# A change to a kernel

A Trainium2 kernel in raw Bass. Each change is traced through the code before it is run; then its result is given, and at the end why.

## The inputs

From the reference program:

~~~python
kernel_name = 'mk_seq_postln_d1_jaxref_r4_cf3726'
_drawn_inputs = setup_inputs
def setup_inputs(seed: int=0):
    np.random.seed(seed)
    _w = jnp.asarray
    def _L0_attn_setup():
        import jax, jax.numpy as jnp
        import numpy as np
        import math
        D_MODEL = 256
        N_HEADS = 16
        D_HEAD = D_MODEL // N_HEADS
        key = jax.random.key(seed)
        k1, k2, k3 = jax.random.split(key, 3)
        x = jax.random.normal(k1, (4, 512, D_MODEL), dtype=jnp.float32)
        s = 1.0 / math.sqrt(D_MODEL)
        W_qkv = jax.random.uniform(k2, (3 * D_MODEL, D_MODEL), jnp.float32, -s, s)
        W_proj = jax.random.uniform(k3, (D_MODEL, D_MODEL), jnp.float32, -s, s)
        return {'x': x, 'W_qkv': W_qkv, 'W_proj': W_proj}
    _L0_attn_in = _L0_attn_setup()
    def _L0_ffn_setup():
        import jax, jax.numpy as jnp
        import numpy as np
        DIM = 256
        HIDDEN = 768
        SCALE = 1.0 / 127.0
        def _dequant(w_int, dtype):
            return w_int.astype(dtype) * jnp.asarray(SCALE, dtype)
        key = jax.random.key(seed)
        k_x, k_g, k_u, k_d = jax.random.split(key, 4)
        x = jax.random.normal(k_x, (4, 512, DIM), dtype=jnp.float32)
        w_gate = jax.random.randint(k_g, (HIDDEN, DIM), -127, 128, dtype=jnp.int32)
        w_up = jax.random.randint(k_u, (HIDDEN, DIM), -127, 128, dtype=jnp.int32)
        w_down = jax.random.randint(k_d, (DIM, HIDDEN), -127, 128, dtype=jnp.int32)
        return {'x': x, 'w_gate': w_gate, 'w_up': w_up, 'w_down': w_down}
    _L0_ffn_in = _L0_ffn_setup()
    _d = {'L0_attn_x': _L0_attn_in['x'], 'L0_attn_W_qkv': _L0_attn_in['W_qkv'], 'L0_attn_W_proj': _L0_attn_in['W_proj'], 'L0_ffn_w_gate': _L0_ffn_in['w_gate'], 'L0_ffn_w_up': _L0_ffn_in['w_up'], 'L0_ffn_w_down': _L0_ffn_in['w_down']}
    _x0 = _d['L0_attn_x']
    _d['L0_attn_x'] = jax.random.normal(jax.random.fold_in(jax.random.key(seed), 1), (8, 1024, 256), dtype=_x0.dtype)
    del _x0
    return _d
def setup_inputs(seed=0):
    import zlib
    import numpy as np
    out = dict(_drawn_inputs(seed))
    spreads = {}
    factors = {}
    for name, (base, spread) in spreads.items():
        noise = np.random.default_rng([zlib.crc32(name.encode()), seed]).standard_normal(out[name].shape)
        drawn = base * np.exp(spread * noise) if base else spread * noise
        out[name] = jnp.asarray(drawn.astype(out[name].dtype))
    for name, factor in factors.items():
        out[name] = (out[name] * factor).astype(out[name].dtype)
    return out
~~~

## The kernel

This version passes the check below. Parts that the changes do not touch are left out, as marked.

~~~python
from contextlib import ExitStack
import concourse.bass as bass
from concourse import mybir
F32 = mybir.dt.float32
BF16 = mybir.dt.bfloat16
F16 = mybir.dt.float16
I32 = mybir.dt.int32
ALU = mybir.AluOpType
ACT = mybir.ActivationFunctionType
AX = mybir.AxisListType
RING = 3
def attention_order(groups, slots, diagonal, units, weights):
# ... lines 13 to 21 stand in the diff
    ns, nu, hg = len(slots), len(units), 4
    mx = nu
    pe = act = dve = pool = o_free = 0
# ... lines 25 to 39 stand in the diff
            could.append((max(bank[banks % 3], rows[st // hg // ns]), "st"))
        if pv in ready:
            could.append((max(ready[pv], o_free if slots[pv % ns][1] == 0 else 0), "pv"))
        best = None
        for avail, kind in could:
# ... lines 45 to 55 left out
        _, start, what = best
# ... lines 57 to 74 left out
        if what == "mT":
# ... lines 76 to 80 left out
            turned, banks = turned + 1, banks + 1
        elif what == "max":
            g, u = divmod(mx, nu)
            cols, masked, heads = units[u]
# ... lines 85 to 88 left out
            mx, pairs = mx + 1, pairs + 1
# ... lines 90 to 92 left out
        elif what == "wt":
# ... lines 94 to 97 left out
            turned_w, pairs = turned_w + 1, pairs + 1
        elif what == "pv":
            pe += PV[0] + slots[pv % ns][2] * PV[1]
            pv_end[pv] = pe
            g, s = divmod(pv, ns)
            order.append(("pv", g, s))
            pv += 1
            if s == ns - 1 or slots[s + 1][0] != slots[s][0]:
# ... lines 106 to 119 stand in the diff
    P = 128
    B, T, D = x.shape
    HID = w_gate.shape[0]
    H = 16
    DH = D // H
    NTOK = B * T
    CH = 512
    NCH = NTOK // CH
    TILES = CH // P
    KC = D // P
    HC = HID // P
    QT = T // P
    HG = 4
    NG = H // HG
    GROUPS = B * NG
# ... lines 135 to 139 left out
    PAIRS = [(HI, HI), (HI, LO), (LO, HI)]
# ... lines 141 to 146 left out
    HQ = QT // 2
    slots = [(0, kt, HQ - kt) for kt in range(HQ)]
# ... lines 149 to 158 left out
    NU = len(max_units)
    def unit_cols(unit):
        return min(QT // 2, unit[1] + 1 - QT // 2 * unit[2])
    def on_diagonal(unit):
        return unit[1] // (QT // 2) == unit[2]
    HALF_END = [HQ - 1, NS - 1]
    xf = x.rearrange("b t d -> (b t) d")
    of = out.rearrange("b t d -> (b t) d")
    x_tiles = xf.rearrange("(c p) d -> p c d", p=P)
# ... lines 168 to 176 stand in the diff
        def sem(name):
            return ctx.enter_context(nc.semaphore(name))
        ps = ctx.enter_context(nc.psum_tensor("ps", [P, 8, 512], F32))
        ident = sb("ident", [P, P], F32)
# ... lines 181 to 202 left out
        x1_hi_rows = sb("x1_hi_rows", [P, TILES, D], F16)
        x1_lo_rows = sb("x1_lo_rows", [P, TILES, D], F16)
        x1_hi = sb("x1_hi", [P, KC, CH], F16)
        x1_lo = sb("x1_lo", [P, KC, CH], F16)
        x_rows = [x1_hi_rows, x1_lo_rows]
# ... lines 208 to 213 stand in the diff
        wdown_b = sb("wdown_b", [P, KC, HID], BF16)
        x1 = [sb(f"x1_{i}", [P, TILES, D], F32) for i in range(2)]
        stats = sb("stats", [P, 2, TILES, 6], F32)
        mean_var = sb("mean_var", [P, 2, TILES, 2], F32)
        var_eps = sb("var_eps", [P, 2, TILES], F32)
        rstd = sb("rstd", [P, 2, TILES], F32)
        with ExitStack() as early:
            def sb_early(name, shape, dt):
                return early.enter_context(nc.sbuf_tensor(name, shape, dt))
# ... lines 223 to 226 left out
        with ExitStack() as middle:
            def sb_middle(name, shape, dt):
                return middle.enter_context(nc.sbuf_tensor(name, shape, dt))
            q_stack = [sb_middle(f"q_stack{i}", [P, HG // 2, T], F16) for i in range(4)]
            v_flat = [sb_middle(f"v_flat{i}", [P, QT, HG * DH], F32) for i in range(2)]
            k_stack = [sb_middle(f"k_stack{i}", [P, HG // 2, T], F16) for i in range(4)]
            unit_rows = sb_middle("unit_rows", [2, HG // 2, T], F16)
            v_ones = [sb_middle(f"v_ones{i}", [P, QT, HG, 32], F32) for i in range(2)]
            probs = [sb_middle(f"probs{i}", [P, HG, CH], F32) for i in range(RING)]
# ... lines 236 to 246 stand in the diff
        h_lo = sb("h_lo", [P, HC, CH], F16)
        z_sb = [sb(f"z_sb{i}", [P, TILES, D], F32) for i in range(2)]
        w_loaded = {n: sem(f"w_loaded_{n}") for n in ("qkv", "proj", "gate", "up", "down")}
# ... lines 250 to 281 left out
        s_ready = sem("s_ready")
        s_free = sem("s_free")
# ... lines 284 to 286 left out
        max_rows_loaded = sem("max_rows_loaded")
        st_ready = sem("st_ready")
        exp_done = sem("exp_done")
# ... lines 290 to 300 stand in the diff
        rstd_done = [sem("rstd1_done"), sem("rstd2_done")]
        x1_ready = sem("x1_ready")
        x1_hi_split = sem("x1_hi_split")
        x1_lo_split = sem("x1_lo_split")
        x1t_ready = [sem("x1t_hi_ready"), sem("x1t_lo_ready")]
        x1_done = [sem("x1_hi_done"), sem("x1_lo_done")]
# ... lines 307 to 324 left out
        for kc in range(KC):
# ... lines 326 to 328 left out
        for kc in range(KC):
# ... lines 330 to 335 left out
        for hc in range(0, HC, 2):
# ... lines 337 to 341 left out
        late_units = [u for u in units if u[0] != "qkv"]
# ... lines 343 to 349 left out
        def tile_cols(t):
            return slice(t * P, (t + 1) * P)
# ... lines 352 to 368 stand in the diff
        def qkv_bank(c, n):
            return 4 + (6 * c + n) % 4
        BANK_USES = GROUPS * (NE + 1)
        block = ctx.enter_context(nc.Block())
        @block.sync
        def _(sp):
            sp.dma_start(wqkv_n[:], w_qkv.rearrange("(r p) d -> p r d", p=P)).then_inc(w_loaded["qkv"], 16)
            for c in range(4):
                sp.dma_start(x_sb[c][:], x_tiles[:, c * TILES:(c + 1) * TILES, :]).then_inc(x_loaded[c], 16)
            sp.dma_start(wproj_n[:], w_proj.rearrange("(r p) d -> p r d", p=P)).then_inc(w_loaded["proj"], 16)
            sp.dma_start(wgate_n[:], w_gate.rearrange("(r p) d -> p r d", p=P)).then_inc(w_loaded["gate"], 16)
            sp.dma_start(wup_n[:], w_up.rearrange("(r p) d -> p r d", p=P)).then_inc(w_loaded["up"], 16)
            sp.dma_start(wdown_n[:], w_down.rearrange("(r p) d -> p r d", p=P)).then_inc(w_loaded["down"], 16)
            def load_stacks(n, blocks=range(len(PAIRS))):
                b, g = divmod(n, NG)
                for r in blocks:
                    pair = PAIRS[r]
                    for which, stack in ((0, q_stack), (1, k_stack)):
                        src = qk_dram[which, pair[which], g * HG * DH:(g + 1) * HG * DH, b * T:(b + 1) * T]
                        by_side = src.rearrange("(p i r) t -> i r p t", p=HG // 2, i=2)
                        for i in range(2):
                            row = i * SIDE + r * DH
                            sp.dma_start(stack[g][row:row + DH, :, :], by_side[i]).then_inc(stack_loaded[g], 16)
# ... lines 392 to 411 left out
            def chunk_a(c):
                if c + 4 < NCH:
                    sp.wait_ge(x_lo_split, c + 1)
                    sp.dma_start(x_sb[c % 4][:], x_tiles[:, (c + 4) * TILES:(c + 5) * TILES, :]
                                 ).then_inc(x_loaded[c % 4], 16)
                for m in range(4):
                    sp.wait_ge(qk_bank_free, 4 * c + 4 + m + 1)
# ... lines 419 to 425 left out
                sp.wait_ge(v_copied[0], c + 2)
                sp.wait_ge(v_copied[1], c + 2)
                sp.dma_start(v_tiles[:, c * TILES:(c + 1) * TILES, :], v_sb[c % 2][:]).then_inc(v_stored[c % 2], 16)
            def load_max_rows(n):
                sp.wait_ge(exp_done, 3 + bank_use["mT", n] + 1)
                for part in range(2):
                    for i in range(2):
                        row = i * SIDE + ROWS + part
                        sp.dma_start(q_stack[n % NG][row:row + 1, :, :].rearrange("r p (t c) -> r (p t) c", c=P),
                                     max_rows[part * NM + i * HG // 2 * QT:part * NM + (i + 1) * HG // 2 * QT, :]
# ... lines 436 to 458 stand in the diff
                    if step[1] == 0:
                        for par in range(2):
                            for m in range(4):
                                sp.wait_ge(parts_stored[par][m], 16 * (NCH // 2 + 1))
                            sp.wait_ge(v_stored[par], 16 * (NCH // 2 + 1))
                    sp.wait_ge(pv_done, RING + NS * (step[1] + 1))
                    load_stacks(step[1] + NG)
# ... lines 466 to 473 stand in the diff
            def store_out(c, par):
                sp.wait_ge(out_ready, c + 1)
                sp.dma_start(out_tiles[:, bass.ds(c * TILES, TILES), :], z_sb[par][:]).then_inc(out_stored[par], 16)
# ... lines 477 to 482 stand in the diff
            load_behind(NCH - 3, 1)
            for c in range(NCH - 4, NCH):
                store_out(c, c % 2)
            for par in range(2):
                sp.wait_ge(out_stored[par], 16 * (NCH // 2 + 1))
        @block.gpsimd
        def _(pool):
            pool.memset(ident[:], 0.0).then_inc(consts_ready, 1)
# ... lines 491 to 499 left out
            pool.tensor_copy(ident_bf[:], ident[:]).then_inc(consts_ready, 1)
            pool.tensor_copy(ident_f16[:], ident[:]).then_inc(consts_ready, 1)
# ... lines 502 to 521 left out
            for i in range(2):
                pool.memset(v_ones[i][:, :, :, DH:32], 1.0).then_inc(preset, 1)
# ... lines 524 to 534 left out
            def expand_v(n):
# ... lines 536 to 538 left out
                pool.tensor_copy(v_ones[n % 2][:, :, :, 0:DH],
                                 v_flat[n % 2][:].rearrange("p t (j d) -> p t j d", j=HG)).then_inc(v_expanded, 1)
            def mask(n, s):
                pool.wait_ge(exp_done, 3 + bank_use["st", n, s, HG - 1] + 1)
# ... lines 543 to 554 stand in the diff
                            inverse_deviation(0, ln1_step, 0)
            pool.sem_inc(h_lo_done, 3)
            def chunk_c(c, has_prev, has_next):
                for hc in range(HC):
                    if hc == 2 and has_next:
                        inverse_deviation(0, ln1_step, c + 1)
# ... lines 561 to 566 stand in the diff
            for c in range(1, NCH - 1):
                chunk_c(c, True, True)
            chunk_c(NCH - 1, True, False)
            inverse_deviation(1, ln2_step, NCH - 1)
        @block.scalar
        def _(act):
            act.sem_inc(xt_copied[0], 1)
            act.sem_inc(v_copied[0], 1)
            act.sem_inc(v_copied[1], 1)
            for m in range(4):
                for par in range(2):
                    act.sem_inc(parts_stored[par][m], 16)
# ... lines 579 to 598 left out
            def chunk_a(c):
# ... lines 600 to 608 left out
                for k in range(2):
                    act.wait_ge(v_ready, 2 * c + 4 + k + 1)
                    act.copy(v_sb[c % 2][:, 2 * k:2 * k + 2, :].rearrange("p t d -> p (t d)"),
                             ps[:, qkv_bank(c, 4 + k), :]).then_inc(v_copied[k], 1)
# ... lines 613 to 618 left out
            split_x_hi(1)
            for c in range(NCH):
# ... lines 621 to 626 stand in the diff
            scale_of_batch = act.alloc_register("scale_of_batch")
            act.wait_ge(scale_ready, B)
            def exponential(step):
                _, n, s, j = step
                w = slots[s][2] * P
                use = bank_use[step]
                act.wait_ge(st_ready, HG * (NS * n + s) + j + 1)
                if j == 0:
                    act.wait_ge(pv_done, NS * n + s + 1)
                act.activation(probs[(NS * n + s) % RING][:, j, 0:w], ps[:, 4 + use % 3, 0:w], ACT.Exp,
# ... lines 637 to 648 stand in the diff
                        act.reg_load(scale_of_batch, exp_scale[0:1, step[1] // NG:step[1] // NG + 1].bitcast(I32))
                    exponential(step)
                elif step[0] == "oC":
                    copy_o(*step[1:])
                elif step[0] == "mT":
# ... lines 654 to 661 stand in the diff
            def x1_high(c):
                act.wait_ge(x1t_ready[0], c + 1)
                act.copy(x1_hi[:], bank_f16(0)).then_inc(x1_done[0], 1)
            def chunk_c(c, par, has_next):
                for hc in range(HC + 1):
                    if hc < HC:
                        act.wait_ge(gate_ready, HC * c + hc + 1)
                        act.wait_ge(h_done, HC * c + hc + 1)
                        act.activation(silu[hc % 2][:], ps[:, 4 + 2 * (hc % 2), :], ACT.Silu,
                                       scale=W_SCALE).then_inc(silu_done, 1)
                    if hc == HC - 1 and has_next:
                        split_x1(c + 1, 1 - par)
                    if hc >= 1:
                        if hc == 1:
                            act.wait_ge(down_ready, 2 * c + 2)
                        act.wait_ge(h_done, HC * c + 2 + hc)
# ... lines 678 to 689 stand in the diff
        @block.vector
        def _(dve):
# ... lines 692 to 699 left out
            dve.sem_inc(xt_copied[1], 1)
            dve.sem_inc(qk_bank_free, 4)
            dve.sem_inc(s_free, 2)
            for par in range(2):
                dve.sem_inc(v_stored[par], 16)
            def split_x_lo(c):
# ... lines 706 to 708 left out
                dve.scalar_tensor_tensor(out=x_rows[LO][:], in0=x_sb[c % 4][:], scalar=x_scale[:, c // 2:c // 2 + 1],
                                         in1=x_rows[HI][:], op0=ALU.mult, op1=ALU.subtract).then_inc(x_lo_split, 1)
# ... lines 711 to 743 left out
            def row_maxima(step):
                use = pair_use[step]
                p, qt, half = unit = max_units[step[2]]
# ... lines 747 to 794 left out
            dve.tensor_scalar(w_scale[:], w_scale[:], 2.0, None, ALU.mult).then_inc(w_scale_step, 1)
# ... lines 796 to 802 left out
            split_w_lo(3)
            x_maximum(2)
# ... lines 805 to 831 stand in the diff
                                         in1=x_sb[par][:, 2 * k:2 * k + 2, :].rearrange("p t d -> p (t d)"),
                                         op0=ALU.mult, op1=ALU.add).then_inc(y_done, 1)
            def ln_stats(ln, step, c, buf, tiles):
                for t in tiles:
                    last = dve.bn_stats(stats[:, ln, t, :], buf[:, t, :])
                if TILES - 1 in tiles:
                    last.then_inc(step, 1)
            def ln_variance(ln, step, c):
                dve.wait_ge(step, 3 * c + 1)
                dve.sem_inc(dve_passed, 1)
                for t in range(TILES):
                    last = dve.bn_aggr(mean_var[:, ln, t, :], stats[:, ln, t, :])
                last.then_inc(step, 1)
                dve.wait_ge(step, 3 * c + 2)
                dve.tensor_scalar(var_eps[:, ln, :], mean_var[:, ln, :, 1], EPS, None, ALU.add).then_inc(step, 1)
            def ln_apply(ln, c, buf, done):
                dve.wait_ge(rstd_done[ln], c + 1)
                for t in range(TILES):
                    last = dve.tensor_scalar(buf[:, t, :], buf[:, t, :], mean_var[:, ln, t, 0:1],
                                             rstd[:, ln, t:t + 1], ALU.subtract, ALU.mult)
                last.then_inc(done, 1)
            for step in order:
                if step[0] == "max":
# ... lines 855 to 869 stand in the diff
                    ln_stats(0, ln1_step, 0, x1[0], range(TILES))
                    ln_variance(0, ln1_step, 0)
                    ln_apply(0, 0, x1[0], x1_ready)
            dve.sem_inc(h_done, 2)
            dve.sem_inc(z_done, 2)
            for par in range(2):
                dve.sem_inc(out_stored[par], 16)
            def z_banks(c, i, par):
                for k in range(2):
# ... lines 879 to 881 left out
                    dve.scalar_tensor_tensor(out=z_sb[par][:, 2 * k:2 * k + 2, :].rearrange("p t d -> p (t d)"),
                                             in0=ps[:, 2 + k, :], scalar=2.0 * W_SCALE,
                                             in1=x1[par][:, 2 * k:2 * k + 2, :].rearrange("p t d -> p (t d)"),
                                             op0=ALU.mult, op1=ALU.add).then_inc(z_done, 1)
# ... lines 886 to 888 left out
            def x1_low(c):
                dve.wait_ge(x1t_ready[1], c + 1)
                dve.tensor_copy(x1_lo[:], bank_f16(1)).then_inc(x1_done[1], 1)
            def hidden(c, hc):
                dve.wait_ge(silu_done, HC * c + hc + 1)
                dve.wait_ge(up_ready, HC * c + hc + 1)
# ... lines 895 to 901 stand in the diff
                hidden(c, 0)
                if has_next:
                    y_bank(n, ni, npar, 0)
                    y_bank(n, ni, npar, 1)
                hidden(c, 1)
                if has_next:
                    dve.wait_ge(y_done, 2 * n + 2)
                    ln_stats(0, ln1_step, n, x1[npar], range(TILES))
                    ln_variance(0, ln1_step, n)
                hidden(c, 2)
                hidden(c, 3)
                if has_next:
                    ln_apply(0, n, x1[npar], x1_ready)
                hidden(c, 4)
                hidden(c, 5)
                if has_next:
                    split_x1(n, npar)
                if has_prev:
                    dve.wait_ge(z_done, 2 * c + 2)
                    ln_stats(1, ln2_step, c - 1, z_sb[npar], range(TILES))
                    ln_variance(1, ln2_step, c - 1)
                if has_next:
# ... lines 924 to 940 stand in the diff
            ln_variance(1, ln2_step, NCH - 1)
            ln_apply(1, NCH - 1, z_sb[1], out_ready)
        @block.tensor
        def _(pe):
            def turn_weights(unit, b, ready):
                name, tiles, dst = unit
                for n, tile in enumerate(tiles):
                    last = pe.transpose(unit_bank(unit, b)[:, tile_cols(n)], tile,
                                        ident_bf[:] if name in casts else ident[:])
                last.then_inc(ready, 1)
# ... lines 951 to 954 left out
            pe.sem_inc(v_ready, 4)
            def turn_x(c):
                for part, split in ((HI, x_hi_split), (LO, x_lo_split)):
                    pe.wait_ge(split, c + 1)
                    pe.wait_ge(xt_copied[part], c + 1)
                    for kc in range(KC):
                        for t in range(TILES):
                            last = pe.transpose(bank_f16(part)[:, kc, tile_cols(t)],
# ... lines 963 to 970 left out
            def queries_or_keys(c, m):
                wait_for_bank(c, m)
                for kc in range(KC):
                    for w, part in ((HI, HI), (HI, LO), (LO, HI)):
                        last = pe.matmul(ps[:, qkv_bank(c, m), :], wqkv_t[w][:, kc, m * P:(m + 1) * P], x_t[c % 2][part][:, kc, :],
# ... lines 976 to 978 left out
            def scores_for_max(step):
                use = pair_use[step]
# ... lines 981 to 986 left out
                for p, c0 in ((0, 0), (1, CH // 2)) if p is None else ((p, 0),):
                    for i in range(2):
                        rows = slice(i * SIDE, i * SIDE + ROWS)
                        last = pe.matmul(ps[:, 2 * pair_of(use) + i, c0:c0 + w], q_stack[g][rows, p, tile_cols(qt)],
                                         k_stack[g][rows, p, half * CH:half * CH + w], start=True,
                                         stop=not on_diagonal(unit))
                    for h, cols in ((0, P), (1, SIDE)) if on_diagonal(unit) else ():
                        for i in range(2):
                            last = pe.matmul(ps[:, 2 * pair_of(use) + i, c0 + w - cols:c0 + w], one_of_half[sides[i], h, :],
                                             above[sides[i], i * SIDE:i * SIDE + cols], start=False, stop=h == 1)
                last.then_inc(s_ready, 1)
            def chunk_a(c):
# ... lines 999 to 1010 left out
                for k in range(2):
                    wait_for_bank(c, 4 + k)
                    for t in (2 * k, 2 * k + 1):
                        for kc in range(KC):
                            for part, w in ((HI, HI), (HI, LO), (LO, HI)):
                                last = pe.matmul(ps[:, qkv_bank(c, 4 + k), (t % 2) * D:(t % 2 + 1) * D],
# ... lines 1017 to 1039 left out
            def scores(step):
                _, n, s, j = step
                use = bank_use[step]
                half, kt, w = slots[s]
# ... lines 1044 to 1046 left out
                pe.wait_ge(exp_done, use + 1)
# ... lines 1048 to 1050 left out
                pe.matmul(ps[:, 4 + use % 3, 0:w * P], k_stack[n % NG][rows, p, tile_cols(kt)],
                          q_stack[n % NG][rows, p, q0:q0 + w * P], start=True, stop=True).then_inc(st_ready, 1)
            def values(n, s):
                half, kt, w = slots[s]
# ... lines 1055 to 1059 left out
                if kt == 0:
                    pe.wait_ge(o_copied, 1 + 2 * n + half)
                if s in diagonal:
                    pe.wait_ge(masked, ND * n + diagonal.index(s) + 1)
                else:
                    pe.wait_ge(exp_done, 3 + bank_use["st", n, s, HG - 1] + 1)
                for j in range(HG):
# ... lines 1067 to 1082 stand in the diff
                pe.wait_ge(w_loaded[name], 16)
                if name in casts:
# ... lines 1085 to 1105 stand in the diff
            for step in order:
                if step[0] == "st":
                    scores(step)
                elif step[0] == "pv":
                    values(*step[1:])
                elif step[0] == "max":
                    scores_for_max(step)
                elif step[0] == "mT":
# ... lines 1114 to 1125 stand in the diff
            pe.wait_ge(o_copied, 1 + 2 * GROUPS)
            pe.sem_inc(down_ready, 2)
            def turn_x1(c, part):
                rows, split = ((x1_hi_rows, x1_hi_split), (x1_lo_rows, x1_lo_split))[part]
                pe.wait_ge(split, c + 1)
                for kc in range(KC):
                    for t in range(TILES):
# ... lines 1133 to 1139 stand in the diff
                    if hc == 1 and has_next:
                        pe.wait_ge(z_done, 2 * c + 2)
                        project(c + 1)
                    pe.wait_ge(h_done, HC * c + hc + 1)
                    for w, bank, ready in ((wgate_t, 4, gate_ready), (wup_t, 5, up_ready)):
                        for kc in range(KC):
                            for part in (x1_hi, x1_lo):
                                last = pe.matmul(ps[:, bank + 2 * (hc % 2), :], w[:, kc, hc * P:(hc + 1) * P], part[:, kc, :],
                                                 start=kc == 0 and part is x1_hi, stop=kc == KC - 1 and part is x1_lo)
                        last.then_inc(ready, 1)
                if has_next:
                    pe.wait_ge(y_done, 2 * c + 4)
# ... lines 1152 to 1159 stand in the diff
                            last = pe.matmul(ps[:, 2 + t // 2, (t % 2) * D:(t % 2 + 1) * D], part[:, hc, tile_cols(t)],
                                             wdown_t[:, hc, :], start=hc == 0 and part is h_hi and t % 2 == 0,
                                             stop=hc == HC - 1 and part is h_lo, skip_group_check=True)
                        if hc == HC - 1 and t % 2:
# ... lines 1164 to 1176 stand in the diff
    import concourse.bacc as _bacc
    from concourse import mybir as _mybir
    from concourse.bass_utils import run_bass_kernel_spmd as _run
    nc = _bacc.Bacc("TRN2", target_bir_lowering=False, num_devices=1)
    arrays, args = {}, []
    for name in _INS:
        a = _np.ascontiguousarray(inputs[name])
        arrays[f"in_{name}"] = a
        args.append(nc.dram_tensor(f"in_{name}", a.shape, _mybir.dt.from_np(a.dtype), kind="ExternalInput").ap())
# ... lines 1186 to 1189 left out
~~~

## The check

Each version is built for the chip and then run in the instruction-level simulator with its race detector on. The run must end, and the outputs must be finite and agree with the reference within bounds. A version can fail by a data race, a semaphore race, a deadlock, NaN or inf, wrong values, a read of memory that it has not written, or a refusal by the build. The simulator fills memory that was never written with NaN and refuses most reads of bytes that still belong to an earlier tile.

## Change 1, to the kernel above

~~~diff
--- before.py
+++ after.py
@@ -13,9 +13,9 @@
     COLS, ISSUE = 54, 8
     EXP, EXP_END, PE_ACT, ACT_PE = (60, 107), 110, 200, 50
     MAX, MAX_END, PE_DVE, DVE_PE = (65, 134), 85, 200, 58
-    MASKS, PV, TURN = 90, (145, 214), 440
+    MASKS, PV = 90, (145, 214)
     CAUSAL, ACT_POOL, POOL_PE = 594, 200, 100
-    COPY, COPY_ROWS, SPLIT, NORMALISE = 478, 170, 800, 650
+    COPY, COPY_ROWS, SPLIT = 478, 170, 800
     ROWS_MOVED, WEIGHT = 2700, (350, 450)
     KEEP_ACT, KEEP_DVE, KEEP_PV, KEEP_TURN, FULL, WHOLE = 1000, 1000, 600, 500, 3000, 20000
     LAG_MAX, GROUPS_AHEAD = 1.5, 2
@@ -25,15 +25,13 @@
     half_free, bank, pair = [0, 0], [0, 0, 0], [0, 0]
     banks = pairs = st = pv = turned = turned_w = 0
     rows, parts, ready, pv_end = {}, {0: 0}, {}, {}
-    order, turns = [], []
-    while pv < groups * ns or turns:
+    order = []
+    while pv < groups * ns or turned_w < weights:
         could = []
         if turned in parts:
             could.append((max(bank[banks % 3], parts[turned]), "mT"))
         if mx == groups * nu and turned_w < weights:
             could.append((pair[pairs % 2], "wt"))
-        if turns and (turns[0][:2] != (groups - 2, 1) or turned_w == weights):
-            could.append((max(turns[0][2], pair[pairs % 2]), "oT"))
         if mx < groups * nu and mx // nu <= pv // ns + GROUPS_AHEAD:
             could.append((pair[pairs % 2], "max"))
         if st < groups * ns * hg and st // hg < pv + RING and st // hg // ns in rows:
@@ -106,14 +104,6 @@
                 act = max(act, pe + PE_ACT) + COPY
                 o_free = act + EXP_END + ACT_PE
                 order.append(("oC", g, slots[s][0]))
-                turns.append((g, slots[s][0], o_free))
-        else:
-            g, half, _ = turns.pop(0)
-            pe += TURN
-            dve = max(dve, pe + PE_DVE) + NORMALISE
-            pair[pairs % 2] = dve + MAX_END + DVE_PE
-            pairs += 1
-            order.append(("oT", g, half))
         half_free = [pe, pe]
     return order
 def block_kernel(nc, x, w_qkv, w_proj, w_gate, w_up, w_down, out):
@@ -168,9 +158,10 @@
     out_tiles = of.rearrange("(c p) d -> p c d", p=P)
     qk_dram = nc.dram_tensor("qk_parts", [2, 2, D, NTOK], F16, kind="Internal").ap()
     v_dram = nc.dram_tensor("v_rows", [NTOK, D], F32, kind="Internal").ap()
-    a_dram = nc.dram_tensor("attn_rows", [NTOK, D], F32, kind="Internal").ap()
+    a_dram = nc.dram_tensor("attn_t", [H * 32, NTOK], F32, kind="Internal").ap()
     v_tiles = v_dram.rearrange("(c p) d -> p c d", p=P)
-    a_tiles = a_dram.rearrange("(c p) d -> p c d", p=P)
+    a_heads = a_dram.rearrange("(h e) t -> h e t", e=32)
+    r_dram = nc.dram_tensor("attn_recips", [H, NTOK], F32, kind="Internal").ap()
     with ExitStack() as ctx:
         def sb(name, shape, dt):
             return ctx.enter_context(nc.sbuf_tensor(name, shape, dt))
@@ -208,6 +199,8 @@
         x_t = [[x1_hi, x1_lo], [sb("x_t_hi", [P, KC, CH], F16), sb("x_t_lo", [P, KC, CH], F16)]]
         parts = [[sb(f"parts{par}{m}", [P, 2, CH], F16) for m in range(4)] for par in range(2)]
         v_sb = [sb(f"v_sb{i}", [P, TILES, D], F32) for i in range(2)]
+        recips = [sb(f"recips{i}", [P, KC, CH], F32) for i in range(2)]
+        sums = [sb(f"sums{i}", [P, P], F32) for i in range(2)]
         wproj_n = sb("wproj_n", [P, KC, D], F32)
         wgate_b = sb("wgate_b", [P, HC, D], BF16)
         wup_b = sb("wup_b", [P, HC, D], BF16)
@@ -236,11 +229,8 @@
             row_max = sb_middle("row_max", [P, 2, 2, HG // 2, QT], F32)
             max_parts = sb_middle("max_parts", [P, 3, NM], F16)
             max_rows = sb_middle("max_rows", [3 * NM, P], F16)
-            o_sb = sb_middle("o_sb", [P, CH], F32)
-            recip = sb_middle("recip", [P, 2, HQ, HG], F32)
-            attn_sb = [sb_middle(f"attn_sb{i}", [P, HQ, HG, DH], F32) for i in range(2)]
-        a_sb = v_sb
-        a_t = sb("a_t", [P, KC, CH], F32)
+            o_sb = [sb_middle(f"o_sb{i}", [P, CH], F32) for i in range(2)]
+        a_t = [tile[:].rearrange("p t d -> p (t d)").rearrange("p (k c) -> p k c", k=KC) for tile in v_sb]
         silu = [sb(f"silu{i}", [P, CH], F32) for i in range(2)]
         h_sb = [sb(f"h_sb{i}", [P, CH], F32) for i in range(3)]
         h_hi = sb("h_hi", [P, HC, CH], F16)
@@ -290,11 +280,13 @@
         masked = sem("masked")
         pv_done = sem("pv_done")
         o_copied = sem("o_copied")
-        recip_done = sem("recip_done")
         attn_stored = [sem(f"attn_stored{i}") for i in range(2)]
         xa_loaded = [sem(f"xa_loaded{i}") for i in range(2)]
-        at_ready = sem("at_ready")
-        at_copied = [sem("at_copied_act"), sem("at_copied_dve")]
+        a_loaded = [sem(f"a_loaded{i}") for i in range(2)]
+        a_scaled = sem("a_scaled")
+        sums_loaded = [sem(f"sums_loaded{i}") for i in range(2)]
+        recip_done = sem("recip_done")
+        recip_stored = [sem(f"recip_stored{i}") for i in range(2)]
         proj_ready = sem("proj_ready")
         y_done = sem("y_done")
         ln1_step = sem("ln1_step")
@@ -352,17 +344,19 @@
         order = attention_order(GROUPS, slots, diagonal,
                                 [(unit_cols(u), on_diagonal(u), HG if u[0] is None else 2) for u in max_units],
                                 len(late_units))
-        after = order.index(("oT", GROUPS - 2, 1)) + 1
-        order.insert(after, ("aT",))
+        after = order.index(("wt", len(late_units) - 1))
         for part in range(2):
             for _ in range(2):
                 after = next(k for k in range(after + 1, len(order)) if order[k][0] == "pv")
             order.insert(after + 1, ("pj", part))
         assert order.index(("pj", 1)) < order.index(("pv", GROUPS - 1, HQ + QT // 2))
+        for b in range(B - 1):
+            for kind, half in (("rl", 0), ("rc", 1)):
+                order.insert(order.index(("oC", NG * (b + 1), half)) + 1, (kind, b))
         bank_use = {step: n for n, step in enumerate(s for s in order if s[0] in ("st", "mT"))}
         pair_use = {("max", 0, u): u for u in range(NU)}
-        pair_use.update({step: NU + n for n, step in enumerate(s for s in order if s[0] in ("max", "oT", "wt"))})
-        PAIR_USES = GROUPS * (NU + 2) + len(late_units)
+        pair_use.update({step: NU + n for n, step in enumerate(s for s in order if s[0] in ("max", "wt"))})
+        PAIR_USES = GROUPS * NU + len(late_units)
         FIRST_MAXIMA = {5 + k: (2 * k, 2 * k + 1) for k in range(NU // 2)}
         def pair_of(use):
             return 1 if use < NU else use % 2
@@ -436,23 +430,41 @@
                                      ).then_inc(max_rows_loaded, 16)
             def store_attn(n, half):
                 b, g = divmod(n, NG)
-                sp.wait_ge(s_free, 2 + pair_use["oT", n, half] + 1)
-                sp.dma_start(a_tiles[:, b * QT + half * HQ:b * QT + (half + 1) * HQ, g * HG * DH:(g + 1) * HG * DH],
-                             attn_sb[half][:].rearrange("p t j d -> p t (j d)")).then_inc(attn_stored[half], 16)
+                sp.wait_ge(o_copied, 1 + 2 * n + half + 1)
+                sp.dma_start(a_dram[g * P:(g + 1) * P, b * T + half * CH:b * T + (half + 1) * CH],
+                             o_sb[half][:]).then_inc(attn_stored[half], 16)
             for c in range(NCH):
                 chunk_a(c)
             def load_xa(c, par):
                 sp.dma_start(x_sb[par][:], x_tiles[:, bass.ds(c * TILES, TILES), :]).then_inc(xa_loaded[par], 16)
-                sp.dma_start(a_sb[par][:], a_tiles[:, bass.ds(c * TILES, TILES), :]).then_inc(xa_loaded[par], 16)
+                sp.wait_ge(recip_stored[c // 2 % 2], 16 * (c // 4 + 1))
+                for kc in range(KC):
+                    heads, cols = slice(kc * H // KC, (kc + 1) * H // KC), slice(c * CH, (c + 1) * CH)
+                    sp.dma_start(a_t[par][:, kc, :], a_heads[heads, 0:DH, cols]).then_inc(a_loaded[par], 16)
+                    sp.dma_start(recips[par][:, kc, :], r_dram[heads, cols].unsqueeze(1).to_broadcast([H // KC, DH, CH])
+                                 ).then_inc(a_loaded[par], 16)
+            def load_sums(b):
+                for half in range(2):
+                    sp.wait_ge(attn_stored[half], 16 * NG * (b + 1) + 16)
+                if b > 1:
+                    sp.wait_ge(recip_stored[b % 2], 16 * (b // 2))
+                sp.dma_start(sums[b % 2][:], a_heads[:, DH, b * T:(b + 1) * T].rearrange("h (t c) -> h t c", c=P)
+                             ).then_inc(sums_loaded[b % 2], 16)
+            def store_recips(b):
+                sp.wait_ge(recip_done, b + 1)
+                sp.dma_start(r_dram[:, b * T:(b + 1) * T].rearrange("h (t c) -> h t c", c=P), sums[b % 2][:]
+                             ).then_inc(recip_stored[b % 2], 16)
             for step in order:
                 if step[0] == "mT":
                     load_max_rows(step[1])
-                elif step[0] == "oT":
+                elif step[0] == "oC":
                     n, half = step[1:]
                     store_attn(n, half)
-                    if (n, half) == (NG, 1):
-                        for k in range(2):
-                            sp.wait_ge(attn_stored[k], 16 * (NG + 1))
+                elif step[0] == "rl":
+                    load_sums(step[1])
+                elif step[0] == "rc":
+                    store_recips(step[1])
+                    if step[1] == 1:
                         load_xa(0, 0)
                         load_xa(1, 1)
                 elif step[0] == "pv" and step[2] == NS - 1 and step[1] + NG < GROUPS:
@@ -466,8 +478,7 @@
                 elif step[0] == "pv" and step[2] == 1 and step[1] + 2 < GROUPS:
                     sp.wait_ge(v_expanded, step[1] + 1)
                     load_v(step[1] + 2)
-            for half in range(2):
-                sp.wait_ge(attn_stored[half], 16 * (GROUPS + 1))
+            load_sums(B - 1)
             def load_behind(c, par):
                 sp.wait_ge(y_done, 2 * c + 2)
                 load_xa(c + 2, par)
@@ -477,6 +488,8 @@
             load_behind(0, 0)
             for i in range(0, PAIRS_C):
                 load_behind(2 * i + 1, 1)
+                if i == 0:
+                    store_recips(B - 1)
                 store_out(2 * i, 0)
                 load_behind(2 * i + 2, 0)
                 store_out(2 * i + 1, 1)
@@ -543,12 +556,17 @@
                 tile = probs[(NS * n + s) % RING][:, :, 0:P]
                 pool.affine_select(out=tile, in_=tile, compare_op=ALU.is_ge, fill=0.0, base=0,
                                    pattern=[[0, HG], [1, P]], channel_multiplier=-1).then_inc(masked, 1)
+            def scale_attn(c):
+                pool.wait_ge(a_loaded[c % 2], 64 * (c // 2 + 1))
+                pool.tensor_tensor(a_t[c % 2], a_t[c % 2], recips[c % 2][:], ALU.mult).then_inc(a_scaled, 1)
             expand_v(0)
             for step in order:
                 if step[0] == "st" and step[3] == HG - 1 and step[2] in diagonal:
                     n, s = step[1:3]
                     mask(n, s)
                     if s == HQ - 1:
+                        if n in (3 * NG, 4 * NG):
+                            scale_attn(n // NG - 3)
                         if n < GROUPS - 1:
                             expand_v(n + 1)
                         else:
@@ -561,6 +579,8 @@
                     pool.wait_ge(h_hi_done, HC * c + hc + 1)
                     pool.tensor_tensor(h_lo[:, hc, :], h_sb[hc % 3][:], h_hi[:, hc, :],
                                        ALU.subtract).then_inc(h_lo_done, 1)
+                if c + 2 < NCH:
+                    scale_attn(c + 2)
                 if has_prev:
                     inverse_deviation(1, ln2_step, c - 1)
             chunk_c(0, False, True)
@@ -621,6 +641,8 @@
                 chunk_a(c)
             act.sem_inc(exp_done, 3)
             act.sem_inc(o_copied, 1)
+            for half in range(2):
+                act.sem_inc(attn_stored[half], 16)
             def copy_max_rows(turned, bank):
                 act.wait_ge(max_turned, turned)
                 act.copy(max_rows[:], bank_flat16(bank)[0:3 * NM, 0:P]).then_inc(exp_done, 1)
@@ -637,12 +659,8 @@
                                scale=scale_of_batch).then_inc(exp_done, 1)
             def copy_o(n, half):
                 act.wait_ge(pv_done, RING + NS * n + HALF_END[half] + 1)
-                act.wait_ge(recip_done, 2 * n + half + 1)
-                act.copy(o_sb[:], ps[:, 7, :]).then_inc(o_copied, 1)
-            def copy_at(c):
-                act.wait_ge(at_ready, 2 * c + 1)
-                act.wait_ge(proj_ready, 2 * c + 2)
-                act.copy(a_t[:, 0, :], ps[:, 0, :]).then_inc(at_copied[0], 1)
+                act.wait_ge(attn_stored[half], 16 * n + 16)
+                act.copy(o_sb[half][:], ps[:, 7, :]).then_inc(o_copied, 1)
             for step in order:
                 if step[0] == "st":
                     if step[1] % NG == 0 and step[2:] == (0, 0):
@@ -654,8 +672,6 @@
                     if step[1]:
                         act.wait_ge(max_rows_loaded, 64 * step[1])
                     copy_max_rows(step[1] + 1, 4 + bank_use[step] % 3)
-                elif step[0] == "aT":
-                    copy_at(0)
             def split_x1(c, par):
                 act.wait_ge(x1_ready, c + 1)
                 act.copy(x1_hi_rows[:], x1[par][:]).then_inc(x1_hi_split, 1)
@@ -678,12 +694,10 @@
                         act.copy(h_hi[:, hc - 1, :], h_sb[(hc - 1) % 3][:]).then_inc(h_hi_done, 1)
             split_x1(0, 0)
             x1_high(0)
-            copy_at(1)
             for i in range(0, PAIRS_LOOPED):
                 for par in range(2):
                     chunk_c(2 * i + par, par, True)
                     x1_high(2 * i + par + 1)
-                    copy_at(2 * i + par + 2)
             chunk_c(NCH - 2, 0, True)
             x1_high(NCH - 1)
             chunk_c(NCH - 1, 1, False)
@@ -805,27 +819,12 @@
             split_x_lo(1)
             for c in range(NCH):
                 chunk_a(c)
-            dve.sem_inc(recip_done, 1)
-            for half in range(2):
-                dve.sem_inc(attn_stored[half], 16)
-            def normalise(step):
-                use = pair_use[step]
-                _, n, half = step
-                turned = ps[:, 2 * (use % 2), :].rearrange("p (t j e) -> p t j e", t=HQ, j=HG)
-                dve.wait_ge(s_ready, use + 1)
-                dve.reciprocal(recip[:, half], turned[:, :, :, DH]).then_inc(recip_done, 1)
-                dve.wait_ge(recip_done, 1 + 2 * n + half + 1)
-                dve.wait_ge(attn_stored[half], 16 * n + 16)
-                dve.tensor_tensor(attn_sb[half][:], turned[:, :, :, 0:DH],
-                                  recip[:, half].unsqueeze(3).to_broadcast([P, HQ, HG, DH]),
-                                  ALU.mult).then_inc(s_free, 1)
-            def copy_at(c):
-                dve.wait_ge(at_ready, 2 * c + 2)
-                dve.wait_ge(proj_ready, 2 * c + 2)
-                dve.tensor_copy(a_t[:, 1, :], ps[:, 1, :]).then_inc(at_copied[1], 1)
+            def invert_sums(b):
+                dve.wait_ge(sums_loaded[b % 2], 16 * (b // 2 + 1))
+                dve.reciprocal(sums[b % 2][:], sums[b % 2][:]).then_inc(recip_done, 1)
             def y_bank(c, i, par, k):
                 if k == 0:
-                    dve.wait_ge(xa_loaded[par], 32 * i + 32)
+                    dve.wait_ge(xa_loaded[par], 16 * i + 16)
                 dve.wait_ge(proj_ready, 2 * c + 2 + k + 1)
                 dve.scalar_tensor_tensor(out=x1[par][:, 2 * k:2 * k + 2, :].rearrange("p t d -> p (t d)"),
                                          in0=ps[:, 2 + k, :], scalar=v_scale[:, c // 2:c // 2 + 1],
@@ -855,15 +854,14 @@
                     row_maxima(step)
                     if step[2] == NU - 1:
                         split_max(step[1])
-                elif step[0] == "oT":
-                    normalise(step)
                 elif step[0] == "wt":
                     use = pair_use[step]
                     dve.wait_ge(s_ready, use + 1)
                     dve.tensor_copy(late_units[step[1]][2],
                                     unit_bank(late_units[step[1]], 2 * (use % 2))).then_inc(s_free, 1)
-                elif step[0] == "aT":
-                    copy_at(0)
+                elif step[0] == "rc":
+                    invert_sums(step[1])
+                elif step == ("pj", 1):
                     y_bank(0, 0, 0, 0)
                     y_bank(0, 0, 0, 1)
                     dve.wait_ge(y_done, 2)
@@ -895,7 +893,7 @@
                 dve.wait_ge(h_lo_done, HC * c + hc + 1)
                 dve.scalar_tensor_tensor(out=h_sb[hc % 3][:], in0=ps[:, 5 + 2 * (hc % 2), :], scalar=0.5 * W_SCALE,
                                          in1=silu[hc % 2][:], op0=ALU.mult, op1=ALU.mult).then_inc(h_done, 1)
-            def chunk_c(c, i, par, has_prev, has_next, has_third):
+            def chunk_c(c, i, par, has_prev, has_next):
                 n, ni, npar = c + 1, i + par, 1 - par
                 if has_prev:
                     z_banks(c - 1, i + par - 1, npar)
@@ -924,17 +922,15 @@
                     x1_low(n)
                 if has_prev:
                     ln_apply(1, c - 1, z_sb[npar], out_ready)
-                if has_third:
-                    copy_at(c + 2)
             split_x1(0, 0)
             x1_low(0)
-            copy_at(1)
-            chunk_c(0, 0, 0, False, True, True)
+            chunk_c(0, 0, 0, False, True)
+            invert_sums(B - 1)
             for i in range(0, PAIRS_C):
-                chunk_c(2 * i + 1, i, 1, True, True, True)
-                chunk_c(2 * i + 2, i + 1, 0, True, True, True)
+                chunk_c(2 * i + 1, i, 1, True, True)
+                chunk_c(2 * i + 2, i + 1, 0, True, True)
             for c in range(NCH - 3, NCH):
-                chunk_c(c, c // 2, c % 2, True, c < NCH - 1, c < NCH - 2)
+                chunk_c(c, c // 2, c % 2, True, c < NCH - 1)
             z_banks(NCH - 1, PAIRS_LOOPED, 1)
             dve.wait_ge(z_done, 2 * NCH + 2)
             ln_stats(1, ln2_step, NCH - 1, z_sb[1], range(TILES))
@@ -1067,16 +1063,6 @@
                     last = pe.matmul(ps[32 * j:32 * j + 32, 7, c0:c0 + w * P], v_ones[n % 2][:, kt, j, :],
                                      probs[(NS * n + s) % RING][:, j, 0:w * P], start=kt == 0, stop=s == HALF_END[half])
                 last.then_inc(pv_done, 1)
-            def turn_o(step):
-                _, n, half = step
-                use = pair_use[step]
-                pe.wait_ge(o_copied, 1 + 2 * n + half + 1)
-                pe.wait_ge(s_free, use + 1)
-                if n == GROUPS - 1:
-                    pe.wait_ge(y_done, 2)
-                for t in range(HQ):
-                    last = pe.transpose(ps[:, 2 * (use % 2), tile_cols(t)], o_sb[:, tile_cols(t)], ident[:])
-                last.then_inc(s_ready, 1)
             def turn_late_weights(step):
                 name = late_units[step[1]][0]
                 use = pair_use[step]
@@ -1085,21 +1071,11 @@
                     pe.wait_ge(w_cast, casts[name])
                 pe.wait_ge(s_free, use + 1)
                 turn_weights(late_units[step[1]], 2 * (use % 2), s_ready)
-            def turn_attn(c, i, par, first=False):
-                pe.wait_ge(xa_loaded[par], 32 * i + 32)
-                if not first:
-                    pe.wait_ge(x1_done[0], c)
-                    pe.wait_ge(x1_done[1], c)
-                for kc in range(KC):
-                    for t in range(TILES):
-                        last = pe.transpose(ps[:, kc, tile_cols(t)], a_sb[par][:, t, kc * P:(kc + 1) * P], ident[:])
-                    last.then_inc(at_ready, 1)
             def project(c, tiles=range(TILES)):
-                pe.wait_ge(at_copied[0], c + 1)
-                pe.wait_ge(at_copied[1], c + 1)
+                pe.wait_ge(a_scaled, c + 1)
                 for t in tiles:
                     for kc in range(KC):
-                        last = pe.matmul(ps[:, 2 + t // 2, (t % 2) * D:(t % 2 + 1) * D], a_t[:, kc, tile_cols(t)],
+                        last = pe.matmul(ps[:, 2 + t // 2, (t % 2) * D:(t % 2 + 1) * D], a_t[c % 2][:, kc, tile_cols(t)],
                                          wproj_t[:, kc, :], start=kc == 0, stop=kc == KC - 1)
                     if t % 2:
                         last.then_inc(proj_ready, 1)
@@ -1114,12 +1090,9 @@
                     turn_max(step)
                 elif step[0] == "wt":
                     turn_late_weights(step)
-                elif step[0] == "oT":
-                    turn_o(step)
-                elif step[0] == "aT":
-                    pe.wait_ge(s_free, 2 + pair_use["oT", GROUPS - 2, 1] + 1)
-                    turn_attn(0, 0, 0, first=True)
                 elif step[0] == "pj":
+                    if step[1] == 0:
+                        pe.wait_ge(s_free, 2 + PAIR_USES)
                     project(0, (0, 1) if step[1] == 0 else (2, 3))
             pe.wait_ge(s_free, 2 + PAIR_USES)
             pe.wait_ge(exp_done, 3 + BANK_USES)
@@ -1133,7 +1106,7 @@
                         last = pe.transpose(bank_f16(part)[:, kc, tile_cols(t)], rows[:, t, kc * P:(kc + 1) * P],
                                             ident_f16[:])
                 last.then_inc(x1t_ready[part], 1)
-            def chunk_c(c, i, par, has_next, has_third):
+            def chunk_c(c, has_next):
                 for part in range(2):
                     pe.wait_ge(x1_done[part], c + 1)
                 for hc in range(HC):
@@ -1152,8 +1125,6 @@
                 for hc in range(HC):
                     if hc in (TURN_HI, TURN_LO) and has_next:
                         turn_x1(c + 1, (TURN_HI, TURN_LO).index(hc))
-                    if hc == 5 and has_third:
-                        turn_attn(c + 2, i + 1, par)
                     pe.wait_ge(h_lo_done, HC * c + 3 + hc + 1)
                     for t in range(TILES):
                         for part in (h_hi, h_lo):
@@ -1164,13 +1135,12 @@
                             last.then_inc(down_ready, 1)
             turn_x1(0, 0)
             turn_x1(0, 1)
-            turn_attn(1, 0, 1)
-            chunk_c(0, 0, 0, True, True)
+            chunk_c(0, True)
             for i in range(0, PAIRS_C):
-                chunk_c(2 * i + 1, i, 1, True, True)
-                chunk_c(2 * i + 2, i + 1, 0, True, True)
+                chunk_c(2 * i + 1, True)
+                chunk_c(2 * i + 2, True)
             for c in range(NCH - 3, NCH):
-                chunk_c(c, c // 2, c % 2, c < NCH - 1, c < NCH - 2)
+                chunk_c(c, c < NCH - 1)
 _INS = ["L0_attn_x", "L0_attn_W_qkv", "L0_attn_W_proj", "L0_ffn_w_gate", "L0_ffn_w_up", "L0_ffn_w_down"]
 def kernel(**inputs):
     import numpy as _np
~~~

### Trace

1. Hunks in order.
- `attention_order`: "oT" steps, `turns`, `TURN` and `NORMALISE` go; the loop ends on `pv` and `turned_w`.
- DRAM: `a_dram` becomes [512, 8192] (16 heads × 32 rows); `r_dram` [16, 8192] is new.
- SBUF: `recips` (2 × 4 KiB) and `sums` (2 × 512 B) are new; `o_sb` is doubled; `recip`, `attn_sb` and the old `a_t` go; `a_t` is now a view of `v_sb`.
- Semaphores: `a_loaded`, `a_scaled`, `sums_loaded` and `recip_stored` come; `at_ready` and `at_copied` go.
- Step list: "aT" goes; "rl" and "rc" come; "pj" follows the last "wt"; `PAIR_USES` shrinks.
- sync: `store_attn` from `o_sb`, `load_sums`, `store_recips`, four more DMAs in `load_xa`.
- gpsimd: `scale_attn`.
- scalar: initial `attn_stored` increments, a new wait in `copy_o`, no `copy_at`.
- vector: `invert_sums` replaces `normalise`; y of chunk 0 runs at ("pj", 1).
- tensor: `turn_o` and `turn_attn` go; `project` waits for `a_scaled`.

2. Sizes: x is (8, 1024, 256), so B=8, NCH=16, GROUPS=32, QT=8, HQ=4, NG=4, KC=2. Half 0 has 4 slots; the mask code and the assert fit half 1 having 8, so NS=12.

3. Layout. PSUM rows are `32 * j + e` in bank 7, and group g is stored at `a_dram[g * P:(g + 1) * P`, so row (4g+j)·32+e is head 4g+j, as `a_heads` reads it. Rows 0..15 are values; row 16 comes from the ones of `v_ones[..., DH:32]`, the row sum. `a_heads[heads, 0:DH, cols]` for kc=1 takes heads 8..15, 8·16=128 partitions in feature order kc·128+h·16+d, which `wproj_t[:, kc, :]` needs. The sums tile holds (h, t) on 16·8=128 partitions and is stored in the same order. The broadcast gives each head's reciprocal to its 16 rows. The arithmetic closes.

4. Is a [8, 16, 512] source into a [128, 512] destination accepted? Element counts agree, and the retained `max_rows` DMA already pairs [1, 16, 128] with [16, 128], so exact shape equality is not demanded there. The partition remains dim 0 of each SBUF side, as the Trainium skill's DMA page requires. The stride-0 dimension is on the source, which that page allows. A residual builder risk remains.

5. `o_sb`: `copy_o(n, half)` waits `attn_stored[half]` ≥ 16n+16. ACT itself gave 16, so n=0 passes; n=1 needs 32, the store of group 0; n=31 needs 512, thirty-one stores. Only one store per half is therefore in flight. `store_attn` waits `o_copied` 1+2n+half+1, met by exactly that copy. PE rewrites bank 7 only after `o_copied` 1+2n+half. This closes.

6. `load_sums(b)`: threshold 64(b+1)+16. For b=0 it sits after oC (4, 0); half 0 may have store 4 in flight, so could that increment stand in for an older one? `copy_o(4, 0)` already waited for 80 and SP waited for that copy, so 80 is present before. Half 1 needs store (3, 1), issued earlier. For b=7 the threshold is 528 = 16+16·32. `sums` reuse: b=2 waits `recip_stored[0]` 16; b=7 waits `recip_stored[1]` 48, stores 1, 3 and 5. `invert_sums(b)` waits 16(b//2+1), one load per slot in flight. `recip_done` loses its initial increment and `store_recips` waits b+1, which agrees.

7. `load_xa`: chunk c belongs to batch c//2. c=0 waits `recip_stored[0]` 16; c=4 waits 32, batch 2; c=14 waits `recip_stored[1]` 64, stores 1, 3, 5 and 7. Store 7 is issued at i == 0, far before. Attention rows of the batch were waited for by SP in `load_sums`. Each chunk adds 4·16=64 to `a_loaded`, and `scale_attn` waits 64(c//2+1). Chunk c+2 is issued only after `y_done` 2c+2, which follows `project(c)` and hence the Pool multiply, so neither `a_t` nor `recips` is overwritten while read and no two loads mix counts.

8. `a_t` is `v_sb`: are the V stores out before chunk 0 lands? At the end of group 0 SP waits `v_stored[par]` 16·(NCH//2+1), all stores; "rc" 1 is after oC (8, 1). Closed. Shape: 4·256 = 1024 = 2·512, a contiguous view. `tensor_tensor` on Pool has SBUF operands only.

9. Can new waits form a cycle? DVE at "rc" needs SP's load at "rl", which needs copies and stores earlier in `order`; ACT's wait in `copy_o` is for a store placed earlier too. Pool's `scale_attn(0)` stands at group 12 and needs "rc" 1 from group 8; `scale_attn(1)` at 16. In the late phase Pool `chunk_c(c)` waits for load c+2 before `inverse_deviation(1, ..., c - 1)`. SP reaches that load behind `store_out(c - 2)`: for c=13, after `store_out(11)`, needing the deviation of 11 done in Pool `chunk_c(12)`. No cycle. Invert of batch 7 follows `chunk_c(0)` on DVE, which needs loads 0 and 1 only.

10. "pj": after the last "wt" every max step is in the list (`mx == groups * nu`), so `s_free` 2+PAIR_USES counts 32·NU plus the weights, all met by earlier DVE steps; banks 2 and 3 and `wproj_t` are then settled. Max of group 31 needs pv of group 28 finished, so "rc" 6, after oC (28, 1), precedes. DVE then waits `rstd_done` at `ln_apply`, but has no attention work left; Pool's deviation comes after mask (31, 3) and before the half 1 masks, and the assert keeps ("pj", 1) ahead of pv (31, 8). Would four pv steps remain after the last "wt"? Part of the scheduling lines is left out; if none remained, the build would stop. Group 31's maxima are allowed from group 29 on, and one whole group, 31, stands behind them.

11. Removed waits. `turn_x1(c + 1)` writes banks 0 and 1 after PE's `x1_done[part]` c+1, so x1_high/x1_low of c have read. `y_bank` still waits `proj_ready`, whose initial 2 is in an unprinted line the diff leaves alone. `xa_loaded` is now 16 per chunk and `16 * i + 16` agrees: c=1 uses i=0, c=2 uses 1.

12. Memory reuse: late tensors slide down 4096 B onto `q_stack`, `v_flat` and `k_stack`: 4+6+6+6+8 = 30 KiB, less than before. Silu follows PE's gate matmuls, after all values. `o_sb` lies beyond that range, so its last stores are untouched. Growth before the middle scope is 9216 B, within it −128 B; the total cannot be formed, but listed tensors leave room: middle about 72 KiB, printed outer ones about 64 KiB.

13. Weighing: every count, first and last, agrees and no cycle appears. The riskiest access is loading `a_t` over `v_sb` and scaling it in place; `sp.wait_ge(v_stored[par], 16 * (NCH // 2 + 1))` and `y_done` 2c+2 close it. Remaining doubt is build acceptance of the reshaped DMAs and the unprinted scheduling. The forecast is a pass.

Verdict before the run: it passes the check (chance of passing: 82 in 100).

### Result

The version passed the check. It also gave the right result on a Trainium2 chip.

## Why change 1 passed

A near version read memory that it had not written, or went out of bounds:

~~~text
RuntimeError: Attempt to read data for sbuf tensor q_stack2 (id: 65) accessed memory that's potentially conflicting with
  - sums0 (line 167, 
~~~

From that version to this one:

~~~diff
--- before.py
+++ after.py
@@ -200,4 +200,6 @@
         parts = [[sb(f"parts{par}{m}", [P, 2, CH], F16) for m in range(4)] for par in range(2)]
         v_sb = [sb(f"v_sb{i}", [P, TILES, D], F32) for i in range(2)]
+        recips = [sb(f"recips{i}", [P, KC, CH], F32) for i in range(2)]
+        sums = [sb(f"sums{i}", [P, P], F32) for i in range(2)]
         wproj_n = sb("wproj_n", [P, KC, D], F32)
         wgate_b = sb("wgate_b", [P, HC, D], BF16)
@@ -230,6 +232,4 @@
             o_sb = [sb_middle(f"o_sb{i}", [P, CH], F32) for i in range(2)]
         a_t = [tile[:].rearrange("p t d -> p (t d)").rearrange("p (k c) -> p k c", k=KC) for tile in v_sb]
-        recips = [sb(f"recips{i}", [P, KC, CH], F32) for i in range(2)]
-        sums = [sb(f"sums{i}", [P, P], F32) for i in range(2)]
         silu = [sb(f"silu{i}", [P, CH], F32) for i in range(2)]
         h_sb = [sb(f"h_sb{i}", [P, CH], F32) for i in range(3)]
@@ -566,6 +566,6 @@
                     mask(n, s)
                     if s == HQ - 1:
-                        if n in (2 * NG, 3 * NG):
-                            scale_attn(n // NG - 2)
+                        if n in (3 * NG, 4 * NG):
+                            scale_attn(n // NG - 3)
                         if n < GROUPS - 1:
                             expand_v(n + 1)
~~~

The weak place is `sums`. Step "rl" 0 follows ("oC", 4, 0), so `sp.dma_start(sums[b % 2][:]` writes while `q_stack` and `k_stack` still serve attention.

The passing version declares `sums` and `recips` beside `v_sb`, before the `middle` scope opens, so they share no bytes with it. The near version declares them after that scope, where the allocator may reuse its bytes. `recips` takes 8 KiB; `q_stack0` and `q_stack1` also take 8 KiB, so `sums0` starts at `q_stack2`, the pair the message names.

The rule comes from the message: bytes last written as a later tensor may not, in most reads, be read as the earlier one. `silu`, `h_sb`, `h_hi`, `h_lo` and `z_sb` may stay after the scope because they are first written once attention has ended.

The third hunk likely mends a second fault (not run). With `n in (2 * NG, 3 * NG)` Pool stops after mask (8, 3) for `a_loaded[0]` ≥ 64. Those loads come at "rc" 1, after ("oC", 8, 1), which needs group 8's half 1 masks, queued behind on Pool. Moving the wait to group 12 removes that cycle.

The trace in hindsight. The forecast was right. Steps 12 and 9 bear on it: growth "before the middle scope" and scaling at group 12. Step 12 did not say that `sums` must lie outside the scope because it is written during attention; step 13 named `a_t` over `v_sb` as riskiest instead.

A false figure, in step 12: "middle about 72 KiB". `q_stack` 16, `v_flat` 4, `k_stack` 16, `unit_rows` 4, `v_ones` 8, `probs` 24 and `o_sb` 4 make 76 KiB, before the small maxima tensors. Step 1's "four more DMAs in `load_xa`" leaves out that the `a_sb` load goes: two DMAs become five, three more. The verdict is unaffected.

The result settles step 4's doubt over DMA shapes and step 12's unformed space total. Step 10's four pv steps after the last "wt" rested on left-out scheduling lines; the build settles it.

To carry over. When a change adds buffers to a kernel that reuses a closed allocation scope's bytes, compare each buffer's first write with the last read in that scope. When a helper's wait is put into an in-order queue, check that the awaited loads need nothing queued behind it.
